# A change to a kernel

A Trainium2 kernel in raw Bass. Each change is traced through the code before it is run; then its result is given, and at the end why.

## The inputs

From the reference program:

~~~python
kernel_name = 'mk_prb_d2_jaxref_r8_5c1fb0'
~~~

The reference program's inputs, by name, type and shape:

~~~text
L0_attn_x: float32 [16, 256, 128]
L0_attn_q_w: float32 [128, 128]
L0_attn_q_b: float32 [128]
L0_attn_k_w: float32 [128, 128]
L0_attn_k_b: float32 [128]
L0_attn_v_w: float32 [128, 128]
L0_attn_v_b: float32 [128]
L0_attn_out_w: float32 [128, 128]
L0_attn_out_b: float32 [128]
L0_attn_proj: float32 [32, 8]
L0_attn_gamma: float32 [128]
L0_attn_beta: float32 [128]
L0_ffn_wqkv: float32 [2, 128, 1536]
L0_ffn_q_scale: float32 [2, 64]
L0_ffn_k_scale: float32 [2, 64]
L0_ffn_wo: float32 [2, 512, 128]
L0_ffn_ln_g: float32 [2, 128]
L0_ffn_ln_b: float32 [2, 128]
L0_ffn_w1: float32 [2, 128, 682]
L0_ffn_b1: float32 [2, 682]
L0_ffn_w2: float32 [2, 341, 128]
L0_ffn_b2: float32 [2, 128]
L1_attn_Wk: float32 [128, 128]
L1_attn_bk: float32 [128]
L1_attn_Wq: float32 [128, 128]
L1_attn_bq: float32 [128]
L1_attn_Wv: float32 [128, 128]
L1_attn_bv: float32 [128]
L1_attn_Wo: float32 [128, 128]
L1_attn_bo: float32 [128]
L1_ffn_Wr: float32 [128, 8]
L1_ffn_rb: float32 [8]
L1_ffn_W1: float32 [8, 128, 256]
L1_ffn_W2: float32 [8, 256, 128]
L1_ffn_W3: float32 [8, 128, 256]
L1_ffn_Ws1: float32 [128, 256]
L1_ffn_Ws2: float32 [256, 128]
L1_ffn_Ws3: float32 [128, 256]
~~~

## The kernel

This version passes the check below. Parts that the changes do not touch are left out, as marked.

~~~python
from contextlib import ExitStack
import numpy as np
import concourse.bass as bass
from concourse import mybir
ALU = mybir.AluOpType
ACT = mybir.ActivationFunctionType
AX = mybir.AxisListType
F32 = mybir.dt.float32
BF16 = mybir.dt.bfloat16
I32 = mybir.dt.int32
P = 128
BATCHES, SEQ, D = 16, 256, 128
G = 2
T = G * SEQ
TT = T // P
TURNS = BATCHES // G
FH, FD, FM = 16, 8, 32
LH, LD, WIN, DEPTH = 8, 64, 64, 2
INNER = LH * LD
HID = int(D * 4 * 2 / 3)
HC = [(0, 128), (128, 128), (256, HID - 256)]
AH, AD = 16, 8
EX, EH = 8, 256
NEG = -1e30
LSPAN = 192 + 128
HALF = LD // 2
PAIRS = [(qk, g) for g in range(2) for qk in range(2)]
COUNTS = {
# ... lines 29 to 47 stand in the diff
    "moe_h": 18, "result": 1,
    "vec_step": 1, "route_d": 1, "moe_base": 1,
    "loc_rot": 16, "favor_done": 1, "pool_step": 2, "att_rest": 1, "att_part3": 1, "moe_xw": 8,
    "stack_in": 26 * 16, "nm_out": 16, "nm_in": 32,
}
def consts():
# ... lines 54 to 57 left out
    c["ident4"] = np.tile(np.eye(P), (1, 4)).astype(b)
# ... lines 59 to 105 left out
def build(nc, w, x, out):
    with ExitStack() as ctx:
        def sb(name, shape, dt=F32):
            return ctx.enter_context(nc.sbuf_tensor(name, shape, dt))
        bank = [ctx.enter_context(nc.psum_tensor(f"bank{i}", [P, 512], F32)) for i in range(8)]
        sem = {n: ctx.enter_context(nc.semaphore(n)) for n in COUNTS}
# ... lines 112 to 117 left out
        W = {}
# ... lines 119 to 135 left out
        x1 = sb("x1", [P, TT, D])
# ... lines 137 to 139 left out
        xnT = sb("xnT", [P, T])
# ... lines 141 to 146 left out
        phi = sb("phi", [P, 8, T])
        fp = sb("fp", [P, 4, 384])
        ftm = sb("ftm", [P, TT, D])
        ftT = sb("ftT", [P, T])
        res = sb("res", [P, TT, D])
        lsq = sb("lsq", [P, 2, T])
        lc = sb("lc", [P, 8, T])
        ls = sb("ls", [P, 2, T])
        lr3 = sb("lr3", [P, TT, 8, 16], BF16)
# ... lines 156 to 163 stand in the diff
        csq = lsq[:, 0, :]
        gate = ls
        glu_gates = [ls[:, 0, :], ls[:, 1, :], lsq[:, 1, :]]
        hid = fqs[:, 0:3, :]
        xn2T = sb("xn2T", [P, T])
# ... lines 169 to 171 left out
        parts = sb("parts", [P, 2, 3, T], BF16)
# ... lines 173 to 176 left out
        lp = [fpt[i][:, 0:LSPAN] for i in range(8)]
        QPART, KPART = (0, 0, 1, 1, 0, 2), (0, 1, 0, 1, 2, 0)
        STACK = AD * len(QPART)
# ... lines 180 to 186 stand in the diff
        amx = sb("amx", [P, TT, AH])
        anm = sb("anm", [P, TT, 2, AH], BF16)
        anmT = sb("anmT", [2 * AH, T], BF16)
        apr = [x[:, 4 + i, :] for x in (phi, lc) for i in range(4)]
# ... lines 191 to 197 stand in the diff
        FAVOR_AT = {(0, "sums"): 0, (0, "rT"): 1, (0, "rb", 0): 2, (0, "rb", 2): 3,
                    (0, "mean"): 4, (0, "var"): 5, (0, "gain"): 6, (1, "sums"): 7}
        FAVOR_PV = {(0, "rT"): 0, (0, "rb", 0): 1, (0, "rb", 2): 2, (0, "nmT"): 3,
                    (0, "var"): 4, (0, "gain"): 5, (0, "out"): 6, (1, "nmT"): 7}
# ... lines 202 to 218 stand in the diff
            last_in[i] = (freed_by, count, ahead)
        def favor_jobs(*slot):
            if slot in FAVOR_AT:
                quad = FAVOR_AT[slot]
                if quad % 4 == 0:
                    job("favor_pv", quad // 4, "favor_att", quad // 4 + 1)
                for n in range(4 * quad, 4 * quad + 4):
# ... lines 226 to 232 left out
        for l in range(DEPTH):
# ... lines 234 to 239 left out
            for j in range(TT - 1):
                job("loc_v", TT * l + j, "loc_v", TT * l + j + 1)
            job("loc_sum", l, "loc_sum", l + 1)
            job("loc_v", TT * l + TT - 1, "loc_v", TT * l + TT)
            favor_jobs(l, "sums")
            job("loc_rT", l, "loc_rT", l + 1)
            favor_jobs(l, "rT")
            for p in range(4):
                job("loc_rb", 4 * l + p, "loc_qk", 8 * l + 2 * p + 2)
# ... lines 249 to 258 stand in the diff
                if l == 1 and n == 2:
                    job("favor_out", 0, "favor_res", 1)
                if n >= 1:
                    job("loc_den", k - 1, "loc_rec", k)
                    job("loc_pv", k - 1, "loc_o", k)
# ... lines 264 to 324 left out
        def bank_of(name, k=0):
            return bank[AT[name, k][0]]
        def counters(eng, it):
            def now(name, count):
                return COUNTS[name] * (it + 1) + count
            def prior(name, count=None):
                return COUNTS[name] * it + (COUNTS[name] if count is None else count)
            def freed(name, k=0):
                i, before, ahead = AT[name, k]
                by, count, turn = before if before else last_in[i]
                turn += it - ahead - (0 if before else 1)
                return sem[by], max(COUNTS[by] * (turn + 1) + count, 1)
            return now, prior, freed
        @block.sync
        def _(sp):
# ... lines 340 to 346 left out
            for it in range(TURNS):
                now, prior, freed = counters(sp, it)
                sp.wait_ge(sem["loc_sT_ps"], now("loc_sT_ps", 32))
# ... lines 350 to 364 left out
                sp.wait_ge(sem["att_nmT"], now("att_nmT", 1))
# ... lines 366 to 372 left out
                sp.wait_ge(sem["result"], now("result", 1))
# ... lines 374 to 377 left out
        def _(pool):
# ... lines 379 to 385 left out
            for it in range(TURNS):
                now, prior, freed = counters(pool, it)
# ... lines 388 to 390 left out
                        pool.wait_ge(sem["loc_c"], now("loc_c", 2 * m + 2))
# ... lines 392 to 409 left out
                    pool.wait_ge(sem["moe_w"], now("moe_w", q))
# ... lines 411 to 414 left out
        def _(pe):
# ... lines 416 to 436 left out
            def turn_input(it):
                now, prior, freed = counters(pe, it)
# ... lines 439 to 441 left out
            def favor_queries(it):
                now, prior, freed = counters(pe, it)
                pe.wait_ge(sem["xnT"], now("xnT", 1))
# ... lines 445 to 448 left out
            def favor_values(it):
                now, prior, freed = counters(pe, it)
# ... lines 451 to 459 left out
            for it in range(TURNS):
                now, prior, freed = counters(pe, it)
# ... lines 462 to 487 left out
                def favor_pv(quad):
# ... lines 489 to 491 left out
                        pe.wait_ge(sem["favor_v"], now("favor_v", 1))
                    o = bank_of("favor_pv", b)
                    pe.wait_ge(sem["favor_p"], now("favor_p", 4 * quad + 4))
                    for kt, (p0, q0) in enumerate(((0, 0), (SEQ, P))):
                        for den in range(2):
                            for k in range(4):
                                v = W["ones8"][:, c, :] if den else avz[:, 2 * b + kt, 4 * c + k, :]
                                last = mm(o[32 * k:32 * k + 32, den * SEQ + q0:(den + 1) * SEQ], v,
                                          fpt[(4 * quad + k) % 8][:, p0:p0 + SEQ - q0],
                                          start=(c == 0 and kt == 0 and not den), stop=(c == 3 and kt == 1),
                                          skip_group_check=True)
                    last.then_inc(sem["favor_pv"], 1)
                def favor_heads(*slot):
                    if slot in FAVOR_AT:
                        favor_score(FAVOR_AT[slot])
                    if slot in FAVOR_PV:
                        favor_pv(FAVOR_PV[slot])
# ... lines 509 to 516 left out
                for l in range(DEPTH):
# ... lines 518 to 521 left out
                        pe.wait_ge(sem["loc_sq"], now("loc_sq", 8 * l + 4 * g + 4))
# ... lines 523 to 547 left out
                    pe.wait_ge(*freed("loc_sum", l))
                    pe.wait_ge(sem["loc_ss"], now("loc_ss", l + 1))
# ... lines 550 to 555 left out
                    pe.wait_ge(*freed("loc_rT", l))
                    o = bank_of("loc_rT", l).bitcast(BF16)
                    pe.wait_ge(sem["loc_rs"], now("loc_rs", l + 1))
# ... lines 559 to 564 left out
                    pe.wait_ge(sem["loc_rT"], now("loc_rT", l + 1))
                    for p in range(4):
                        pe.wait_ge(*freed("loc_rb", 4 * l + p))
                        o = bank_of("loc_rb", 4 * l + p)
                        mm(o[:], W["headrow"][:, p, :], lrT[:], start=True, stop=True).then_inc(sem["loc_rb_ps"], 1)
                        favor_heads(l, "rb", p)
                    for g in range(2):
                        k = 8 * l + 4 * g
                        pe.wait_ge(sem["loc_qk"], now("loc_qk", 8 * l + 4 * g + 4))
                        for i in range(4):
                            pe.wait_ge(*freed("loc_max", k + i))
                            mm(bank_of("loc_max", k + i)[:], W["ident4"][:, 0:P], W["winmask"][:], start=True, stop=False,
                               skip_group_check=True)
                        for bt in range(TT):
                            b, t = divmod(bt, 2)
                            q0, c0 = b * SEQ + t * P, bt * P
                            for ab in range(2):
                                c = 2 * g + ab
                                for u in range(1 + t):
                                    k0, m = (b * SEQ + (u + 1) * WIN, WIN) if t else (q0, P)
                                    for i in range(4):
                                        r = slice(32 * i, 32 * i + 32)
                                        ins = mm(bank_of("loc_max", k + i)[u * WIN:u * WIN + m, c0:c0 + P],
                                                 lc[r, c, q0 + u * WIN:q0 + u * WIN + m], lc[r, 4 + c, k0:k0 + P],
# ... lines 589 to 605 stand in the diff
                            mm(bank_of("loc_sT", 4 * k + i)[:, 0:LSPAN], W["ident4"][:, 0:P], W["bandmask"][:],
                               start=True, stop=False, skip_group_check=True)
                        spans = ((0, 0, 192), (192, P, P))
                        for ab in range(2):
                            c = 2 * g + ab
                            for kt, (c0, q0, nq) in enumerate(spans):
                                for i in range(4):
                                    r = slice(32 * i, 32 * i + 32)
# ... lines 614 to 630 stand in the diff
                        for kt, (c0, q0, nq) in enumerate(spans):
                            for i in range(4):
                                last = mm(bank_of("loc_den", k)[32 * i:32 * i + 32, q0:q0 + nq], ones32[:],
                                          lp[4 * (k % 2) + i][:, c0:c0 + nq], start=(kt == 0), stop=(kt == 1),
                                          skip_group_check=True)
                        last.then_inc(sem["loc_den"], 1)
                        pe.wait_ge(*freed("loc_pv", k))
                        pe.wait_ge(sem["loc_v"], now("loc_v", TT * (l + 1)))
                        for ab in range(2):
                            for kt, (c0, q0, nq) in enumerate(spans):
                                for i in range(4):
                                    d0 = (4 * g + i) * LD + ab * HALF
                                    last = mm(bank_of("loc_pv", k)[32 * i:32 * i + 32, ab * SEQ + q0:ab * SEQ + q0 + nq],
                                              lv[:, 2 * b + kt, d0:d0 + HALF], lp[4 * (k % 2) + i][:, c0:c0 + nq],
                                              start=(ab == 0 and kt == 0), stop=(kt == 1), skip_group_check=True)
# ... lines 646 to 651 stand in the diff
                            favor_project()
                        if n >= 1:
                            loc_pv(k - 1)
# ... lines 655 to 661 stand in the diff
                        last.then_inc(sem["loc_wo_ps"], 1)
                    if l == 0:
                        favor_heads(l, "mean")
# ... lines 665 to 727 left out
                    else:
                        for j in range(TT):
                            mm(o[:, j * P:(j + 1) * P], xB[:, j * P:(j + 1) * P], I[:], start=(j == 0), stop=False,
                               skip_group_check=True)
# ... lines 732 to 754 left out
                pe.wait_ge(*freed("att_v"))
# ... lines 756 to 760 left out
                def expert_gate(q):
                    for i in range(2):
                        n = 2 * q + i
                        pe.wait_ge(*freed("moe_g", n))
                        mm(bank_of("moe_g", n)[:], W["mw3"][:, ORDER[q], i * P:(i + 1) * P], xn2T[:],
                           start=True, stop=True).then_inc(sem["moe_g_ps"], 1)
# ... lines 767 to 773 stand in the diff
                        pe.wait_ge(sem["moe_xw"], now("moe_xw", q))
                    for i in range(2):
                        n = 2 * q + i
                        pe.wait_ge(*freed("moe_u", n))
                        mm(bank_of("moe_u", n)[:], W["mw1"][:, ORDER[q], i * P:(i + 1) * P], xw[q % 2] if q else xn2T[:],
                           start=True, stop=True).then_inc(sem["moe_u_ps"], 1)
                def expert_out(q):
                    if q == 0:
                        pe.wait_ge(*freed("final"))
# ... lines 783 to 789 left out
                def att_max(pair):
# ... lines 791 to 794 left out
                    for qt in range(2):
                        for odd in range(2):
                            o = bank_of("att_max", 2 * pair + odd)
                            r = slice(64 * odd, 64 * odd + STACK)
                            ins = mm(o[:, qt * SEQ:(qt + 1) * SEQ], qst[r, hh, t + qt * P:t + qt * P + P],
                                     kst[r, hh, t:t + SEQ], start=True, stop=True)
                            if qt == 1:
                                ins.then_inc(sem["att_max_ps"], 1)
# ... lines 803 to 810 left out
                pe.wait_ge(*freed("route_T"))
# ... lines 812 to 843 left out
                def att_sT(pair):
# ... lines 845 to 848 left out
                    for kt in range(2):
                        for odd in range(2):
                            o = bank_of("att_sT", 2 * pair + odd)
                            r = slice(64 * odd, 64 * odd + STACK + 2)
                            ins = mm(o[:, kt * SEQ:(kt + 1) * SEQ], kst[r, hh, t + kt * P:t + kt * P + P],
# ... lines 854 to 856 left out
                def att_pv(quad):
# ... lines 858 to 860 left out
                        pe.wait_ge(sem["att_v"], now("att_v", 1))
                    o = bank_of("att_pv", b)
                    pe.wait_ge(sem["att_p"], now("att_p", 4 * quad + 4))
                    for kt in range(2):
                        for den in range(2):
                            for j in range(4):
                                v = W["ones8"][:, i, :] if den else avz[:, 2 * b + kt, 4 * i + j, :]
                                last = mm(o[32 * j:32 * j + 32, den * SEQ:(den + 1) * SEQ], v,
                                          apr[(4 * quad + j) % 8][:, kt * SEQ:(kt + 1) * SEQ],
                                          start=(i == 0 and kt == 0 and not den), stop=(i == 3 and kt == 1),
                                          skip_group_check=True)
# ... lines 872 to 877 left out
                def att_project(b):
                    pe.wait_ge(sem["att_o"], now("att_o", b + 1))
                    for j in (2 * b, 2 * b + 1):
                        t = slice(j * P, (j + 1) * P)
                        last = mm(bank_of("final")[:, t], ftT[:, t], W["aw"][:, 3, :], start=False, stop=True,
                                  skip_group_check=True)
# ... lines 884 to 894 left out
        def _(act):
            A = nc.scalar.activation
            act.wait_ge(prep, 14)
            act.wait_ge(started, 6)
            def shifted(src, name, k):
                A(hT[0:64, :, 0:SEQ], src[0:64, :].rearrange("p (b t) -> p b t", b=G), ACT.Copy).then_inc(sem[name], 1)
                A(hT[64:P, :, 1:SEQ + 1], src[64:P, :].rearrange("p (b t) -> p b t", b=G), ACT.Copy).then_inc(sem[name], 1)
            def turn_input(it):
                now, prior, freed = counters(act, it)
                act.wait_ge(sem["xnT_ps"], now("xnT_ps", 1))
                act.wait_ge(sem["x1"], prior("x1"))
                A(xnT[:], bank_of("xnT")[:], ACT.Copy).then_inc(sem["xnT"], 1)
                shifted(bank_of("xnT"), "hT", 0)
                for i in range(2):
                    act.wait_ge(sem["favor_qk_ps"], now("favor_qk_ps", i + 1))
                    A(fqk[:, i, :], bank_of("favor_qk", i)[:], ACT.Identity, bias=fbias[:, i:i + 1],
                            scale=FD ** -0.5).then_inc(sem["favor_qk"], 1)
                for i in range(2):
# ... lines 913 to 919 stand in the diff
                now, prior, freed = counters(act, it)
                for l in range(DEPTH):
                    for c in range(8):
                        n = 8 * l + c
                        act.wait_ge(sem["loc_c"], now("loc_c", n + 1))
                        if c >= 4:
                            act.wait_ge(sem["loc_ss_ps"], now("loc_ss_ps", 2 * l + 1))
                        A(sq4[c % 4], bank_of("loc_raw", n)[:], ACT.Square).then_inc(sem["loc_sq"], 1)
                        if l == 0 and c % 4 == 1:
                            if c == 1:
                                act.wait_ge(sem["att_pv"], prior("att_pv"))
                            for i in range(c - 1, c + 3):
                                act.wait_ge(sem["favor_map_ps"], now("favor_map_ps", i + 1))
                                A(phi[:, i, :], bank_of("favor_map", i)[:], ACT.Exp, bias=phibias[:, 0:1]).then_inc(
                                    sem["favor_phi"], 1)
                    act.wait_ge(sem["loc_ss_ps"], now("loc_ss_ps", 2 * l + 2))
                    A(lsq[:, 0, :], bank_of("loc_ss", l)[:], ACT.Copy).then_inc(sem["loc_ss"], 1)
                    for j in range(TT):
                        n = TT * l + j
                        act.wait_ge(sem["loc_v_ps"], now("loc_v_ps", n + 1))
                        if l:
                            act.wait_ge(sem["loc_pv"], now("loc_pv", 4))
# ... lines 942 to 950 stand in the diff
                        A(lp[k % 8], bank_of("loc_sT", k)[:, 0:LSPAN], ACT.Exp).then_inc(sem["loc_p"], 1)
                    for b in range(G):
                        t = slice(b * SEQ, (b + 1) * SEQ)
                        act.wait_ge(sem["loc_x"], now("loc_x", 2 * l + b + 1))
                        A(hT[0:64, b, 0:SEQ], xB[0:64, t], ACT.Copy).then_inc(sem["glu_h"], 1)
                        A(hT[64:P, b, 1:SEQ + 1], xB[64:P, t], ACT.Copy).then_inc(sem["glu_h"], 1)
                    if l == 0:
                        act.wait_ge(sem["glu_cen"], now("glu_cen", l + 1))
                        A(csq, cen[:], ACT.Square).then_inc(sem["glu_sq"], 1)
# ... lines 960 to 966 left out
                    else:
                        act.wait_ge(sem["glu_cen_ps"], now("glu_cen_ps", 1))
                        A(csq, bank_of("glu_cen")[:], ACT.Square).then_inc(sem["glu_sq"], 1)
                        act.wait_ge(sem["glu_rb_ps"], now("glu_rb_ps", 2))
                        A(cen[:], bank_of("glu_rb", 1)[:], ACT.Copy).then_inc(sem["glu_gain"], 1)
# ... lines 972 to 979 left out
                A(xn2T[:], bank_of("xn2T")[:], ACT.Copy).then_inc(sem["xn2T"], 1)
# ... lines 981 to 985 left out
                act.wait_ge(sem["stack_in"], prior("stack_in"))
                A(parts[:, :, 0, :], aqk, ACT.Copy).then_inc(sem["att_part1"], 1)
                act.wait_ge(sem["route_d"], now("route_d", 1))
                A(rsm[:, 4:6, :], rsm[:, 2:4, :], ACT.Exp).then_inc(sem["route_exp"], 1)
                act.wait_ge(sem["att_rest"], now("att_rest", 1))
                A(parts[:, :, 1, :], arest, ACT.Copy).then_inc(sem["att_part2"], 1)
                def gates(q):
                    for n in (2 * q, 2 * q + 1):
# ... lines 994 to 996 left out
                        A(silu[:, n % 2, :], bank_of("moe_g", n)[:], ACT.Silu).then_inc(sem["moe_silu"], 1)
                def widen(q):
                    act.wait_ge(sem["moe_w_ps"], now("moe_w_ps", q))
                    if q >= 3:
                        act.wait_ge(sem["moe_xw"], now("moe_xw", q - 2))
# ... lines 1002 to 1008 stand in the diff
                    widen(q)
                    gates(q)
                    if q == EX:
                        act.wait_ge(sem["att_nmT_ps"], now("att_nmT_ps", 1))
                        act.wait_ge(sem["nm_out"], prior("nm_out"))
                        A(anmT[:], bank_of("att_nmT")[0:2 * AH, 0:256].bitcast(BF16), ACT.Copy).then_inc(sem["att_nmT"], 1)
                for k in range(G * AH):
# ... lines 1016 to 1018 left out
                    A(apr[k % 8], bank_of("att_sT", k)[:], ACT.Exp).then_inc(sem["att_p"], 1)
# ... lines 1020 to 1022 left out
        def _(dve):
# ... lines 1024 to 1027 left out
            def made(ins):
                done[0] += 1
                ins.then_inc(prep, 1)
# ... lines 1031 to 1036 left out
            for l in range(DEPTH):
                for qk in range(2):
                    for i, (trig, half) in enumerate(((0, 0), (1, 1), (0, 1), (1, 0))):
                        ins = V.tensor_scalar(rot[:, l, qk, i, :], W["rotary"][:, 2 * qk + trig, :],
# ... lines 1041 to 1053 left out
            for g in range(2):
                ins = V.tensor_copy(w1s[:, 1, g * HID:(g + 1) * HID], bank[1 + g][:, 0:HID])
            made(ins)
            step = [0]
            def link(ins):
                step[0] += 1
                ins.then_inc(sem["vec_step"], 1)
                dve.wait_ge(sem["vec_step"], COUNTS["vec_step"] + step[0])
# ... lines 1062 to 1071 left out
            def moments(src):
                for j in range(TT):
                    ins = V.bn_stats(st[:, j, :], src[:, j, :])
                link(ins)
                V.tensor_copy(rt[:, 0:1], W["ident"][:, 0:1])
                for j in range(TT):
                    ins = V.bn_aggr(mv[:, j, :], st[:, j, :])
                link(ins)
            def scale(src, dst, at):
                for j in range(TT):
                    ins = V.tensor_scalar(dst[:, j, :], src[:, j, :], mv[:, j, 0:1], rs[:, at + j:at + j + 1],
                                          ALU.subtract, ALU.mult)
                return ins
            def norm(src, dst, eps):
# ... lines 1086 to 1089 left out
            def by_row(i):
                return W["rows"][:, i, :].unsqueeze(1).broadcast_to([P, TT, D])
            def turn_input(it):
                now, prior, freed = counters(dve, it)
# ... lines 1094 to 1097 left out
            for it in range(TURNS):
                now, prior, freed = counters(dve, it)
                def favor_out(b):
# ... lines 1101 to 1105 left out
                def favor_heads(*slot):
                    if slot in FAVOR_AT:
                        quad = FAVOR_AT[slot]
                        if quad >= 2:
                            dve.wait_ge(sem["favor_pv"], now("favor_pv", quad - 1))
                        for n in range(4 * quad, 4 * quad + 4):
                            dve.wait_ge(sem["favor_score_ps"], now("favor_score_ps", n + 1))
                            V.tensor_tensor(fpt[n % 8], bank_of("favor_score", n)[:, 0:384], W["causal"][:],
                                            ALU.mult).then_inc(sem["favor_p"], 1)
                for l in range(DEPTH):
                    for p, (qk, g) in enumerate(PAIRS):
# ... lines 1117 to 1122 left out
                        if p == 0:
                            if l:
                                dve.wait_ge(sem["loc_sT_ps"], now("loc_sT_ps", 16))
                            else:
                                dve.wait_ge(sem["att_pv"], prior("att_pv"))
# ... lines 1128 to 1130 left out
                        V.tensor_tensor(part[1], raw[0], tab(3), ALU.mult).then_inc(sem["loc_c"], 1)
                        dve.wait_ge(sem["loc_raw_ps"], now("loc_raw_ps", 2 * m + 2))
                        V.tensor_tensor(part[0], raw[1], tab(1), ALU.mult)
                        V.tensor_tensor(v3(lc[:, c + 1, :]), raw[1], tab(2), ALU.mult).then_inc(sem["loc_c"], 1)
                        if m == 0:
                            dve.wait_ge(sem["favor_v_ps"], now("favor_v_ps", 1))
                            dve.wait_ge(sem["att_pv"], prior("att_pv"))
                            for j in range(TT):
                                z = avz[:, j, :, :].rearrange("p h e -> p (h e)")
                                for i in range(4):
                                    ins = V.tensor_tensor(
# ... lines 1142 to 1144 left out
                            ins.then_inc(sem["favor_v"], 1)
                    dve.wait_ge(sem["loc_sum_ps"], now("loc_sum_ps", l + 1))
                    V.tensor_scalar(ra[:, 0:64], bank_of("loc_sum", l)[:, 0:64], 1e-24, None, ALU.max).then_inc(sem["loc_sum"], 1)
                    dve.wait_ge(sem["loc_sum"], now("loc_sum", l + 1))
# ... lines 1149 to 1153 left out
                    link(V.tensor_copy(lr3[:, :, 1, :], rest))
                    V.tensor_tensor(lr3[:, :, 2, :], rest, lr3[:, :, 1, :], ALU.subtract).then_inc(sem["loc_rs"], 1)
                    favor_heads(l, "sums")
                    favor_heads(l, "rT")
                    for p, (qk, g) in enumerate(PAIRS):
                        m = 4 * l + p
                        dve.wait_ge(sem["loc_rb_ps"], now("loc_rb_ps", m + 1))
                        for c in (4 * qk + 2 * g, 4 * qk + 2 * g + 1):
                            dve.wait_ge(sem["loc_rot"], now("loc_rot", 2 * m + c % 2 + 1))
# ... lines 1163 to 1183 stand in the diff
                        dve.wait_ge(sem["loc_pv"], now("loc_pv", k + 1))
                        V.tensor_tensor(loT[:, 2 * g:2 * g + 2, b * SEQ:(b + 1) * SEQ],
                                        bank_of("loc_pv", k)[:].rearrange("p (a t) -> p a t", a=2),
                                        lrec[:, k % 2, :].unsqueeze(1).broadcast_to([P, 2, SEQ]),
                                        ALU.mult).then_inc(sem["loc_o"], 1)
                        if k == 5:
                            dve.wait_ge(sem["favor_out_ps"], now("favor_out_ps", 1))
                            dve.wait_ge(stored, it * 16 + 16)
                            V.tensor_tensor(res[:], bank_of("favor_out")[:].rearrange("p (t d) -> p t d", t=TT), xn[:],
                                                  ALU.add).then_inc(sem["favor_res"], 1)
                            dve.wait_ge(sem["favor_res"], now("favor_res", 1))
                            link(V.tensor_tensor(res[:], res[:], by_row(1), ALU.add))
                    for b in range(G):
                        n, t = 2 * l + b, slice(b * SEQ, (b + 1) * SEQ)
                        dve.wait_ge(sem["loc_wo_ps"], now("loc_wo_ps", n + 1))
                        V.tensor_tensor(xB[:, t], bank_of("loc_wo", n)[:, 0:SEQ], (xB if l else xnT)[:, t],
                                        ALU.add).then_inc(sem["loc_x"], 1)
                    if l == 0:
                        dve.wait_ge(sem["glu_mean_ps"], now("glu_mean_ps", l + 1))
                        dve.wait_ge(sem["glu_h"], now("glu_h", 4))
                        V.tensor_tensor(cen[:].rearrange("p (b t) -> p b t", b=G), hT[:, :, 0:SEQ],
                                              bank_of("glu_mean", l)[:].rearrange("p (b t) -> p b t", b=G),
                                              ALU.subtract).then_inc(sem["glu_cen"], 1)
# ... lines 1207 to 1211 left out
                    V.tensor_scalar(ra[:, 0:TT], bank_of("glu_var", l)[:, 0:TT], 1e-5, None, ALU.add).then_inc(sem["glu_var"], 1)
# ... lines 1213 to 1215 left out
                    if l:
                        dve.wait_ge(sem["glu_rs"], now("glu_rs", 2))
                        scale(res, res, TT).then_inc(sem["favor_norm"], 1)
                    if l == 0:
# ... lines 1220 to 1222 left out
                        for c, (r0, m) in enumerate(HC):
# ... lines 1224 to 1226 left out
                            V.scalar_tensor_tensor(hid[0:m, c, :], bank_of("glu_a", n)[0:m, :],
                                                         b1s[0:m, 6 * l + 2 * c:6 * l + 2 * c + 1],
                                                         gate[0:m, n % 2, :], ALU.add, ALU.mult).then_inc(sem["glu_hid"], 1)
# ... lines 1230 to 1262 left out
                dve.wait_ge(sem["x1"], now("x1", 1))
# ... lines 1264 to 1266 left out
                wide = lambda a: a.unsqueeze(2).broadcast_to([P, TT, EX])
                rank = W["rank"][:].unsqueeze(1).broadcast_to([P, TT, EX])
                logits, choice, one, two, tmp, wf = R[0], R[1], R[2], R[3], R[4], R[5]
                V.tensor_scalar(logits, bank_of("route")[:, 0:TT * EX].rearrange("p (t e) -> p t e", t=TT),
                                      D ** -0.5, None, ALU.mult).then_inc(sem["route_l"], 1)
# ... lines 1272 to 1286 left out
                V.tensor_tensor(rsm[:, 3, :], rsm[:, 7, :], rsm[:, 0, :], ALU.subtract).then_inc(sem["route_d"], 1)
                dve.wait_ge(sem["att_v_ps"], now("att_v_ps", 1))
                for j in range(TT):
                    z = avz[:, j, :, :].rearrange("p h e -> p (h e)")
                    for i in range(4):
                        ins = V.tensor_tensor(
# ... lines 1293 to 1295 left out
                ins.then_inc(sem["att_v"], 1)
                dve.wait_ge(sem["att_part1"], now("att_part1", 1))
                V.tensor_tensor(arest, aqk, parts[:, :, 0, :], ALU.subtract).then_inc(sem["att_rest"], 1)
# ... lines 1299 to 1309 left out
                link(V.tensor_tensor(rest, wf, wf3[:, :, 0, :], ALU.subtract))
                link(V.tensor_copy(wf3[:, :, 1, :], rest))
                V.tensor_tensor(wf3[:, :, 2, :], rest, wf3[:, :, 1, :], ALU.subtract).then_inc(sem["route_w"], 1)
                def expert_hidden(q):
                    for n in (2 * q, 2 * q + 1):
                        dve.wait_ge(sem["moe_u_ps"], now("moe_u_ps", n + 1))
                        dve.wait_ge(sem["moe_silu"], now("moe_silu", n + 1))
                        if q >= 2:
                            dve.wait_ge(sem["moe_out_ps"], now("moe_out_ps", q - 1))
# ... lines 1319 to 1325 stand in the diff
                            b, h = divmod(n, AH)
                            dve.wait_ge(sem["att_max_ps"], now("att_max_ps", n + 1))
                            V.tensor_reduce(amx[:, 2 * b:2 * b + 2, h],
                                            bank_of("att_max", n)[:].rearrange("p (t k) -> p t k", t=2),
                                            AX.X, ALU.max).then_inc(sem["att_mx"], 1)
                for q in range(1, EX):
# ... lines 1332 to 1337 left out
                V.scalar_tensor_tensor(anm[:, :, 1, :], amx[:], -1.0, anm[:, :, 0, :], ALU.mult,
                                       ALU.subtract).then_inc(sem["att_nm"], 1)
                expert_hidden(EX)
                if it + 1 < TURNS:
                    turn_input(it + 1)
                for b in range(G):
                    t = slice(b * SEQ, (b + 1) * SEQ)
                    dve.wait_ge(sem["att_pv"], now("att_pv", 4 * (b + 1)))
                    V.reciprocal(ftm[:].rearrange("p t d -> p (t d)")[:, t], bank_of("att_pv", b)[:, SEQ:2 * SEQ]).then_inc(sem["att_rec"], 1)
                    dve.wait_ge(sem["att_rec"], now("att_rec", b + 1))
                    V.tensor_tensor(ftT[:, t], bank_of("att_pv", b)[:, 0:SEQ], ftm[:].rearrange("p t d -> p (t d)")[:, t],
# ... lines 1349 to 1355 stand in the diff
    import concourse.bacc as _bacc
    from concourse.bass_utils import run_bass_kernel_spmd as _run
    f = {n: np.asarray(a) for n, a in inputs.items()}
    def g(n):
        return f[n]
    def spread(v):
        return np.broadcast_to(v, (P,) + v.shape)
# ... lines 1363 to 1420 left out
~~~

## The check

Each version is built for the chip and then run in the instruction-level simulator with its race detector on. The run must end, and the outputs must be finite and agree with the reference within bounds. A version can fail by a data race, a semaphore race, a deadlock, NaN or inf, wrong values, a read of memory that it has not written, or a refusal by the build. The simulator fills memory that was never written with NaN and refuses most reads of bytes that still belong to an earlier tile.

## Change 1, to the kernel above

~~~diff
--- before.py
+++ after.py
@@ -29,19 +29,19 @@
     "xnT_ps": 1, "favor_qk_ps": 2, "favor_map_ps": 8, "favor_v_ps": 1, "favor_score_ps": 32,
     "favor_pv": 8, "favor_out_ps": 1,
     "loc_raw_ps": 16, "loc_ss_ps": 4, "loc_sum_ps": 2, "loc_rT_ps": 2, "loc_rb_ps": 8, "loc_v_ps": 8,
-    "loc_max_ps": 16, "loc_nmT_ps": 2, "loc_sT_ps": 32, "loc_den": 8, "loc_pv": 8, "loc_wo_ps": 4,
+    "loc_max_ps": 16, "loc_nmT_ps": 4, "loc_sT_ps": 32, "loc_den": 8, "loc_pv": 8, "loc_wo_ps": 4,
     "glu_mean_ps": 1, "glu_cen_ps": 1, "glu_var_ps": 2, "glu_rb_ps": 2, "glu_a_ps": 6, "glu_g_ps": 6, "glu_out_ps": 2,
     "xn2T_ps": 1, "att_qk_ps": 2, "att_v_ps": 1, "att_max_ps": 32, "att_nmT_ps": 1, "att_sT_ps": 32,
     "att_pv": 8, "route_ps": 1, "moe_g_ps": 18, "moe_u_ps": 18, "moe_out_ps": 9,
     "route_T_ps": 1, "moe_w_ps": 8,
     "final_ps": 1,
     "x_kept": 1, "xnT": 1, "hT": 4, "favor_qk": 2, "favor_sq": 2, "favor_phi": 8,
-    "loc_sq": 16, "loc_ss": 2, "loc_rT": 2, "loc_v": 8, "loc_nmT": 2, "loc_p": 32,
+    "loc_sq": 16, "loc_ss": 2, "loc_rT": 2, "loc_v": 8, "loc_nmT": 4, "loc_p": 32,
     "glu_h": 8, "glu_sq": 2, "glu_gain": 1, "glu_gate": 6,
     "xn2T": 1, "att_qk": 2, "att_part1": 1, "att_part2": 1, "att_nmT": 1, "att_p": 32, "route_exp": 1, "moe_silu": 18,
     "route_T": 1, "moe_w": 8,
     "xn": 1, "favor_v": 1, "favor_p": 32, "favor_att": 2, "favor_res": 1, "favor_norm": 1,
-    "loc_c": 16, "loc_sum": 2, "loc_rs": 2, "loc_qk": 16, "loc_mx": 16, "loc_nm": 2,
+    "loc_c": 16, "loc_sum": 2, "loc_rs": 2, "loc_qk": 16, "loc_mx": 16, "loc_nm": 4,
     "loc_rec": 8, "loc_o": 8, "loc_x": 4,
     "glu_cen": 1, "glu_var": 2, "glu_rs": 2, "glu_hn": 1, "glu_gs": 3, "glu_as": 3, "glu_hid": 6, "glu_x": 1,
     "x1": 1, "xn2": 1, "att_v": 1, "att_rec": 2, "att_mx": 32, "att_nm": 1, "att_o": 2, "route_l": 1, "route_w": 1,
@@ -156,8 +156,8 @@
         lrT = sb("lrT", [48, T], BF16)
         lv = sb("lv", [P, TT, INNER])
         lmx = sb("lmx", [P, TT, 4, 2])
-        lnm = sb("lnm", [P, TT, 4, 32], BF16)
-        lnmT = sb("lnmT", [P, T], BF16)
+        lnm = sb("lnm", [P, 2, TT, 4, 32], BF16)
+        lnmT = sb("lnmT", [P, 2, T], BF16)
         loT = mh
         xB = sb("xB", [P, T])
         cen = sb("cen", [P, T])
@@ -180,7 +180,7 @@
         PLACES = [[(w_, st_, g) for g in range(len(QPART)) for w_, (st_, at) in enumerate(((qst, QPART), (kst, KPART)))
                    if at[g] == level] for level in range(3)]
         wf3 = sb("wf3", [P, TT, 3, EX], BF16)
-        wT = sb("wT", [3 * EX, T], BF16)
+        wT = lrT[0:3 * EX, :]
         wide_w = [lsq[:, 0, :], lsq[:, 1, :]]
         xw = [xnT[:], xB[:]]
         avz = sb("avz", [P, TT, AH, 32])
@@ -191,7 +191,6 @@
         route = sb("route", [P, 10, TT * EX])
         rsm = sb("rsm", [P, 8, TT])
         silu = sb("silu", [P, 2, T])
-        moe = sb("moe", [P, TT, D])
         sq4 = [lsq[:, 0, :], lsq[:, 1, :], silu[:, 0, :], silu[:, 1, :]]
         dnm = nc.dram_tensor("dnm", [2, AH, T], BF16, kind="Internal").ap()
         block = ctx.enter_context(nc.Block())
@@ -202,17 +201,17 @@
         ORDER = [EX] + list(range(EX))
         MAX_AT = {3: ((), (0,), (1, 2)), 4: ((3,), (4,), (5,)), 5: ((6,), (7,), (8,)),
                   6: ((9,), (10,), (11,)), 7: ((12,), (13,), (14, 15))}
-        RINGS = {"short": range(0, 6), "long": range(6, 8), "quad": range(0, 4), "norm": range(4, 8),
+        RINGS = {"short": range(0, 6), "long": range(6, 8), "quad": range(0, 4), "norm": range(4, 8), "wide": [4, 5, 6, 0], "wide1": [4, 5, 7, 0],
                  "five": range(0, 5), "seven": [0, 1, 2, 3, 4, 6, 7], "acc": range(5, 6)}
         RING_OF = {"favor_pv": "long", "att_pv": "long", "loc_ss": "long",
                    "loc_sT": "quad", "loc_wo": "quad", "loc_den": "norm", "final": "acc",
                    "route_T": "seven", "moe_g": "seven", "moe_w": "seven", "moe_u": "seven", "att_max": "seven",
-                   "att_nmT": "seven", "xnT": "five", "favor_qk": "five", "favor_v": "acc", "att_v": "acc", "att_sT": "five", "loc_pv": "norm", "favor_out": "norm"}
+                   "att_nmT": "seven", "xnT": "five", "favor_qk": "five", "favor_v": "acc", "att_v": "acc", "att_sT": "five", "loc_pv": "norm", "loc_nmT": "norm", "favor_out": "norm"}
         turns_of = {n: 0 for n in RINGS}
         LONG = [("glu_var", 1), ("glu_rb", 1)]
         last_in, first_in, AT = {}, {}, {}
         def job(name, k, freed_by, count, ahead=0):
-            ring = "long" if (name, k) in LONG else RING_OF[name] if name in RING_OF else "short"
+            ring = ("quad", "wide", "quad", "wide1")[k // 4] if name == "loc_max" else "long" if (name, k) in LONG else RING_OF[name] if name in RING_OF else "short"
             i = RINGS[ring][turns_of[ring] % len(RINGS[ring])]
             turns_of[ring] += 1
             AT[name, k] = (i, last_in[i] if i in last_in else None, ahead)
@@ -249,10 +248,12 @@
                 favor_jobs(l, "rb", p)
             for g in range(2):
                 for i in range(4):
-                    job("loc_max", 8 * l + 4 * g + i, "loc_mx", 8 * l + 4 * g + i + 1)
-            job("loc_nmT", l, "loc_nmT", l + 1)
+                    job("loc_max", 8 * l + 4 * g + i, "loc_mx", 8 * l + 4 * g + (i if g == 0 else (i + 1) % 4) + 1)
+            job("loc_nmT", 2 * l, "loc_nmT", 2 * l + 1)
             for n in range(5):
                 k = 4 * l + n
+                if n == 2:
+                    job("loc_nmT", 2 * l + 1, "loc_nmT", 2 * l + 2)
                 if n < 4:
                     for i in range(4):
                         job("loc_sT", 4 * k + i, "loc_p", 4 * k + i + 1)
@@ -589,17 +590,20 @@
                                                  start=False, stop=(ab == 1), skip_group_check=True)
                                         if bt == TT - 1 and ab == 1 and u == 1:
                                             ins.then_inc(sem["loc_max_ps"], 1)
-                    favor_heads(l, "nmT")
-                    pe.wait_ge(*freed("loc_nmT", l))
-                    o = bank_of("loc_nmT", l).bitcast(BF16)
-                    pe.wait_ge(sem["loc_nm"], now("loc_nm", l + 1))
-                    for j in range(TT):
-                        last = nc.tensor.transpose(o[:, j * P:(j + 1) * P],
-                                                   lnm[:, j, :, :].rearrange("p i s -> p (i s)"),
-                                                   W["ident4"][:, 0:P])
-                    last.then_inc(sem["loc_nmT_ps"], 1)
+                        if g == 0:
+                            favor_heads(l, "nmT")
+                    def maxima_rows(g):
+                        pe.wait_ge(*freed("loc_nmT", 2 * l + g))
+                        o = bank_of("loc_nmT", 2 * l + g).bitcast(BF16)
+                        pe.wait_ge(sem["loc_nm"], now("loc_nm", 2 * l + g + 1))
+                        for j in range(TT):
+                            last = nc.tensor.transpose(o[:, j * P:(j + 1) * P],
+                                                       lnm[:, g, j, :, :].rearrange("p i s -> p (i s)"),
+                                                       W["ident4"][:, 0:P])
+                        last.then_inc(sem["loc_nmT_ps"], 1)
+                    maxima_rows(0)
                     def loc_sT(k):
-                        b, g = divmod(k % 4, 2)
+                        g, b = divmod(k % 4, 2)
                         t = b * SEQ
                         for i in range(4):
                             pe.wait_ge(*freed("loc_sT", 4 * k + i))
@@ -614,17 +618,17 @@
                                     mm(bank_of("loc_sT", 4 * k + i)[:, c0:c0 + nq],
                                        lc[r, 4 + c, t + kt * P:t + kt * P + P], lc[r, c, t + q0:t + q0 + nq],
                                        start=False, stop=False, skip_group_check=True)
-                        if k % 4 == 0:
-                            pe.wait_ge(sem["loc_nmT"], now("loc_nmT", l + 1))
+                        if k % 2 == 0:
+                            pe.wait_ge(sem["loc_nmT"], now("loc_nmT", 2 * l + g + 1))
                         for kt, (c0, q0, nq) in enumerate(spans):
                             for i in range(4):
                                 r = slice(32 * i, 32 * i + 32)
-                                ins = mm(bank_of("loc_sT", 4 * k + i)[:, c0:c0 + nq], W["nmrow"][r, g, :],
-                                         lnmT[r, t + q0:t + q0 + nq], start=False, stop=True, skip_group_check=True)
+                                ins = mm(bank_of("loc_sT", 4 * k + i)[:, c0:c0 + nq], W["nmrow"][r, 0, :],
+                                         lnmT[r, g, t + q0:t + q0 + nq], start=False, stop=True, skip_group_check=True)
                                 if kt == 1:
                                     ins.then_inc(sem["loc_sT_ps"], 1)
                     def loc_pv(k):
-                        b, g = divmod(k % 4, 2)
+                        g, b = divmod(k % 4, 2)
                         pe.wait_ge(*freed("loc_den", k))
                         pe.wait_ge(sem["loc_p"], now("loc_p", 4 * k + 4))
                         spans = ((0, 0, 192), (192, P, P))
@@ -646,6 +650,8 @@
                         last.then_inc(sem["loc_pv"], 1)
                     for n in range(5):
                         k = 4 * l + n
+                        if n == 2:
+                            maxima_rows(1)
                         if n < 4:
                             loc_sT(k)
                         if l == 1 and n == 2:
@@ -655,7 +661,7 @@
                     for b in range(G):
                         n = 2 * l + b
                         pe.wait_ge(*freed("loc_wo", n))
-                        pe.wait_ge(sem["loc_o"], now("loc_o", 2 * n + 2))
+                        pe.wait_ge(sem["loc_o"], now("loc_o", 4 * l + 3 + b))
                         for c in range(4):
                             last = mm(bank_of("loc_wo", n)[:, 0:SEQ], W["wo"][:, l, c, :],
                                       loT[:, c, b * SEQ:(b + 1) * SEQ], start=(c == 0), stop=(c == 3))
@@ -767,7 +773,7 @@
                 def expert_weight(q):
                     pe.wait_ge(*freed("moe_w", q))
                     pe.wait_ge(sem["route_T"], now("route_T", 1))
-                    mm(bank_of("moe_w", q)[:], W["pick"][:, ORDER[q]:ORDER[q] + 1].broadcast_to([3 * EX, P]), wT[:],
+                    mm(bank_of("moe_w", q)[:], W["pick"][:, ORDER[q]:ORDER[q] + 1].broadcast_to([3 * EX, P]), wT,
                        start=True, stop=True).then_inc(sem["moe_w_ps"], 1)
                 def expert_unit(q):
                     if q:
@@ -913,7 +919,7 @@
                     act.wait_ge(sem["favor_qk"], now("favor_qk", i + 1))
                     A(fsq[:, i, :], fqk[:, i, :], ACT.Square).then_inc(sem["favor_sq"], 1)
                 act.wait_ge(x_in_sem, it * 16 + 16)
-                act.wait_ge(sem["moe_base"], prior("moe_base"))
+                act.wait_ge(sem["result"], prior("result"))
                 A(x1[:], x_in[:], ACT.Copy).then_inc(sem["x_kept"], 1)
             turn_input(0)
             for it in range(TURNS):
@@ -942,9 +948,12 @@
                         A(lv[:, j, :], bank_of("loc_v", n)[:], ACT.Copy).then_inc(sem["loc_v"], 1)
                     act.wait_ge(sem["loc_rT_ps"], now("loc_rT_ps", l + 1))
                     A(lrT[:], bank_of("loc_rT", l)[0:48, 0:256].bitcast(BF16), ACT.Copy).then_inc(sem["loc_rT"], 1)
-                    act.wait_ge(sem["loc_nmT_ps"], now("loc_nmT_ps", l + 1))
-                    A(lnmT[:], bank_of("loc_nmT", l)[:, 0:256].bitcast(BF16), ACT.Copy).then_inc(sem["loc_nmT"], 1)
                     for k in range(16 * l, 16 * l + 16):
+                        if k % 8 == 0:
+                            g = k // 8 % 2
+                            act.wait_ge(sem["loc_nmT_ps"], now("loc_nmT_ps", 2 * l + g + 1))
+                            A(lnmT[:, g, :], bank_of("loc_nmT", 2 * l + g)[:, 0:256].bitcast(BF16), ACT.Copy).then_inc(
+                                sem["loc_nmT"], 1)
                         act.wait_ge(sem["loc_sT_ps"], now("loc_sT_ps", k + 1))
                         if k >= 8:
                             act.wait_ge(sem["loc_pv"], now("loc_pv", k // 4 - 1))
@@ -1002,7 +1011,7 @@
                     A(wide_w[q % 2], bank_of("moe_w", q)[:], ACT.Copy).then_inc(sem["moe_w"], 1)
                 gates(0)
                 act.wait_ge(sem["route_T_ps"], now("route_T_ps", 1))
-                A(wT[:], bank_of("route_T")[0:3 * EX, 0:256].bitcast(BF16), ACT.Copy).then_inc(sem["route_T"], 1)
+                A(wT, bank_of("route_T")[0:3 * EX, 0:256].bitcast(BF16), ACT.Copy).then_inc(sem["route_T"], 1)
                 widen(1)
                 gates(1)
                 for q in range(2, EX + 1):
@@ -1163,21 +1172,21 @@
                             V.tensor_tensor(lc[:, c, :], lc[:, c, :], bank_of("loc_rb", m)[:], ALU.mult).then_inc(sem["loc_qk"], 1)
                         favor_heads(l, "rb", p)
                     for g in range(2):
-                        for h in range(4 * g, 4 * g + 4):
+                        for i in range(4) if g == 0 else (3, 0, 1, 2):
+                            h = 4 * g + i
                             dve.wait_ge(sem["loc_max_ps"], now("loc_max_ps", 8 * l + h + 1))
-                            V.tensor_reduce(lmx[:, :, h % 4, g], bank_of("loc_max", 8 * l + h)[:].rearrange("p (j k) -> p j k", j=TT),
+                            V.tensor_reduce(lmx[:, :, i, g], bank_of("loc_max", 8 * l + h)[:].rearrange("p (j k) -> p j k", j=TT),
                                             AX.X, ALU.max).then_inc(sem["loc_mx"], 1)
-                    dve.wait_ge(sem["loc_mx"], now("loc_mx", 8 * (l + 1)))
-                    mx = lmx[:].rearrange("p j i g -> p (j i) g")
-                    hi, lo = [lnm[:].rearrange("p j i s -> p (j i) s")[:, :, s:s + 4:2] for s in range(2)]
-                    link(V.tensor_scalar(hi, mx, -1.0, None, ALU.mult))
-                    ins = V.scalar_tensor_tensor(lo, mx, -1.0, hi, ALU.mult, ALU.subtract)
-                    ins.then_inc(sem["loc_nm"], 1)
+                        dve.wait_ge(sem["loc_mx"], now("loc_mx", 8 * l + 4 * g + 4))
+                        mx = lmx[:].rearrange("p j i g -> p (j i) g")[:, :, g]
+                        hi, lo = [lnm[:, g].rearrange("p j i s -> p (j i) s")[:, :, s] for s in range(2)]
+                        link(V.tensor_scalar(hi, mx, -1.0, None, ALU.mult))
+                        V.scalar_tensor_tensor(lo, mx, -1.0, hi, ALU.mult, ALU.subtract).then_inc(sem["loc_nm"], 1)
                     dve.wait_ge(sem["favor_pv"], now("favor_pv", 4 * l + 4))
                     favor_out(l)
                     for n in range(4):
                         k = 4 * l + n
-                        b, g = divmod(n, 2)
+                        g, b = divmod(n, 2)
                         dve.wait_ge(sem["loc_den"], now("loc_den", k + 1))
                         V.reciprocal(lrec[:, k % 2, :], bank_of("loc_den", k)[:, 0:SEQ]).then_inc(sem["loc_rec"], 1)
                         dve.wait_ge(sem["loc_rec"], now("loc_rec", k + 1))
@@ -1319,7 +1328,7 @@
                         V.tensor_tensor(mh[:, n % 4, :], bank_of("moe_u", n)[:], silu[:, n % 2, :],
                                         ALU.mult).then_inc(sem["moe_h"], 1)
                 expert_hidden(0)
-                V.tensor_tensor(moe[:], x1[:], by_row(5), ALU.add).then_inc(sem["moe_base"], 1)
+                V.tensor_tensor(x1[:], x1[:], by_row(5), ALU.add).then_inc(sem["moe_base"], 1)
                 def att_reduces(q, part):
                     for pair in MAX_AT[q][part] if q in MAX_AT else ():
                         for n in (2 * pair, 2 * pair + 1):
@@ -1349,7 +1358,7 @@
                                     ALU.mult).then_inc(sem["att_o"], 1)
                 dve.wait_ge(sem["final_ps"], now("final_ps", 1))
                 dve.wait_ge(sem["moe_base"], now("moe_base", 1))
-                V.tensor_tensor(res[:], moe[:], bank_of("final")[:].rearrange("p (t d) -> p t d", t=TT),
+                V.tensor_tensor(res[:], x1[:], bank_of("final")[:].rearrange("p (t d) -> p t d", t=TT),
                                       ALU.add).then_inc(sem["result"], 1)
 _WEIGHTS = None
 def kernel(**inputs):
~~~

### Trace

1. Hunks in order.
- COUNTS: `loc_nmT_ps`, `loc_nmT`, `loc_nm` go from 2 to 4.
- `lnm` becomes [P,2,TT,4,32], `lnmT` [P,2,T].
- `wT` becomes `lrT[0:24,:]`; `moe` is dropped.
- Rings "wide" [4,5,6,0] and "wide1" [4,5,7,0] are added; `loc_nmT` joins "norm"; `loc_max` uses quad/wide/quad/wide1.
- Jobs: new `loc_max` release counts; two `loc_nmT` jobs per layer, the second at n == 2.
- PE: `favor_heads(l,"nmT")` moves between the groups; `maxima_rows(g)`; `loc_sT` and `loc_pv` decode (g,b) instead of (b,g); `nmrow[r,0]`; `loc_wo` waits 4l+3+b.
- ACT: x1 copy waits `result`; `lnmT` copied per g at k%8 == 0; wT operand.
- DVE: maxima order (3,0,1,2) for g=1, `loc_nm` per g, (g,b) decode, x1 updated in place, result reads x1.

2. Counts. `maxima_rows` runs for g=0,1 over two layers: 4 increments of `loc_nmT_ps`. ACT copies at k=0,8,16,24: `k // 8 % 2` gives g=0,1,0,1, waits 1,2,3,4. DVE posts `loc_nm` four times; PE waits 2l+g+1. PE waits `loc_nmT` at k=0,2,4,6 for 1,2,3,4. All agree with 4.

3. Do the `loc_max` release counts match DVE's order? g=0: i=0..3 gives 8l+1..8l+4, in order. g=1: DVE reads 3,0,1,2, so those are increments 5,6,7,8. The job gives `(i + 1) % 4 + 1`: i=3 gives 1, i=0 gives 2, i=1 gives 3, i=2 gives 4, plus 4. They match. For i=3 DVE waits `loc_max_ps` 8l+8; PE posts in order of i, so all four matmul groups are complete. The self-wait `8 * l + 4 * g + 4` covers every reduce before `mx` is read.

4. Banks, layer 0. The printed long ring has `loc_ss`, `favor_pv`, the two LONG names and `att_pv`. With `loc_ss` 0 first, it takes bank 6 and `favor_pv` 0 takes 7; the exact lines of the first job are left out. "quad": `loc_max` 0-3 in 0-3. "wide": 4,5,6,0, which avoids 7, where `favor_pv` 0 sits. Bank 0 for g=1 i=3 waits `loc_mx` 1, which DVE can post from g=0 alone. No cycle. Even were the guess on 6 and 7 swapped, the wait would name whatever job was last there.

5. Norm ring, layer 0: nmT0 4, den0 5, pv0 6, nmT1 7, den1 4, pv1 5, den2 6, pv2 7, den3 4, pv3 5. nmT0 waits `loc_mx` 6; den0 waits 7; pv0 waits 8. nmT1 in bank 7 waits `favor_att` 1. Can DVE get there? `favor_out(0)` comes after both `loc_nm` and `favor_pv` 4; PE posts the fourth `favor_pv` between the groups, before `maxima_rows(0)`. DVE does not need `loc_den` before `favor_out`. It closes.

6. Layer 1. Quad used 4+16+2 = 22, so `loc_max` 8-11 sit in 2,3,0,1. "wide1" 4,5,7,0: bank 0 now holds loc_max 10, so g=1 i=3 waits `loc_mx` 11, again a g=0 reduce. `favor_pv` 1 sits in 6 and wide1 skips 6. Norm starts at index 10: nmT2 6, den4 7, pv4 4, nmT3 5, favor_out 6, den5 7, pv5 4, den6 5, pv6 6, den7 7, pv7 4. nmT2 waits `favor_att` 2. DVE's `favor_out(1)` needs `favor_pv` 8, posted in the g == 0 branch, and g=1 maxima, which PE issues before `maxima_rows(0)`. No cycle. pv6 waits `favor_res` 1, which DVE posts at k == 5 after `loc_pv(5)` and `favor_project`, both issued earlier on PE. Good.

7. Does the short ring shift break anything later? It loses 9 jobs per layer: 3 mod 6 after layer 0, 18 ≡ 0 after both. Every short job waits for the bank's own last job, and distances inside the ring are unchanged. Jobs in lines 264 to 324 are left out; nothing printed holds a short bank across a full ring.

8. ACT at k=8 waits `loc_nmT_ps` 2; PE reaches `maxima_rows(1)` after `loc_sT(1)` and `loc_pv(0)`. `loc_pv(0)` needs `loc_p` 4, `loc_sT(2)` needs `loc_p` 8, and ACT posts both before k=8. PE then waits `loc_nmT` 2 before the nmrow matmuls, while the copy at k=8 precedes ACT's `loc_sT_ps` 9 wait. Ordered, not circular.

9. (g,b) decode. k=0..3 is (0,0),(0,1),(1,0),(1,1) on PE and DVE alike. lp slot `4 * (k % 2) + i` equals ACT's k%8. `loc_wo` for b=0 needs k=0 and 2: count 4l+3; for b=1, k=1 and 3: 4l+4. `4 * l + 3 + b` is right.

10. Values of `lnm`. Only columns s=0,1 are written for each g; `nmrow[r,0]` formerly served g=0, whose columns were 0 and 1 (`s:s+4:2`). Columns 2..31 are transposed and contracted too, so they must hold finite values. Columns 4..31 already needed that; the fill is in left-out lines. A whole-tile fill also covers the new half, but that line is unseen.

11. `lnm[:, g]` reuse: DVE's layer-1 write follows layer-1 `loc_max_ps`, which PE posts after its layer-0 transposes; the Trainium skill's TensorE page has matmuls completing in program order. `lnmT[:, g]` is rewritten after the next `loc_nmT_ps`, later than its PE readers likewise.

12. wT over lrT. ACT writes it after `route_T_ps`, later on PE than layer 1's `loc_rb` matmuls. The next lrT write waits for the next turn's `loc_rT_ps`, and ACT's `widen` has already waited for every `moe_w_ps`. The matmul operands are 24 partitions from 0 on both sides, legal.

13. x1 in place. Same element order for input and output on VectorE, at fp32 two-source 1× rate. `result` is preceded by `moe_base` wait, so the read sees the sum. ACT overwrites x1 only after `prior("result")`, i.e. turn it's result for turn it+1, and 0 for the first. Could that wait starve? In `turn_input` it comes last, after xnT, hT and favor_qk; DVE's `turn_input(it + 1)` precedes its final work, and nothing printed before `result` needs `x_kept`. The call site on ACT (1020 to 1022) is unseen; three lines after the exps fit a call after the loop. Inside the loop it would hang.

14. Space: +1024 (lnm) +1024 (lnmT) −1024 (wT) −2048 (moe) = −1024 bytes per partition.

15. Weighing. No fault is met. The riskiest new access is the bank-6 transpose `maxima_rows(0)` in layer 1 over the favor accumulator, closed by `pe.wait_ge(*freed("loc_nmT", 2 * l + g))` on `favor_att`. Remaining doubt lies in the unseen lnm fill and ACT's call site. The forecast is a pass.

Verdict before the run: it passes the check (chance of passing: 86 in 100).

### Result

The version passed the check. It also gave the right result on a Trainium2 chip.

## Why change 1 passed

A near version deadlocked:

~~~text
DeadlockException: Deadlock detected!
simulate(): machine quiescent with 52 timeline(s) still parked — deadlock:
  core 0 I-15569: parked on SemWait { wait: SyncWait { sync_type: semaphore, id: 114, ant_name: Some("loc_nmT_ps"), wait_mode: sem_ge_imm, wait_value: Some(7), wait_reg: None }, receive_overhead_ns: 8 }
  core 0 I-1856: parked on SemWait { wait: SyncWait { sync_type: semaphore, id: 169, ant_name: Some("favor_att"), wait_mode: sem_ge_imm, wait_value: Some(4), wait_reg: None }, receive_overhead_ns: 29 }
[cut]
~~~

From that version to this one:

~~~diff
--- before.py
+++ after.py
@@ -202,5 +202,5 @@
         MAX_AT = {3: ((), (0,), (1, 2)), 4: ((3,), (4,), (5,)), 5: ((6,), (7,), (8,)),
                   6: ((9,), (10,), (11,)), 7: ((12,), (13,), (14, 15))}
-        RINGS = {"short": range(0, 6), "long": range(6, 8), "quad": range(0, 4), "norm": range(4, 8), "wide": [4, 5, 6, 0],
+        RINGS = {"short": range(0, 6), "long": range(6, 8), "quad": range(0, 4), "norm": range(4, 8), "wide": [4, 5, 6, 0], "wide1": [4, 5, 7, 0],
                  "five": range(0, 5), "seven": [0, 1, 2, 3, 4, 6, 7], "acc": range(5, 6)}
         RING_OF = {"favor_pv": "long", "att_pv": "long", "loc_ss": "long",
@@ -212,5 +212,5 @@
         last_in, first_in, AT = {}, {}, {}
         def job(name, k, freed_by, count, ahead=0):
-            ring = ("quad", "wide")[k // 4 % 2] if name == "loc_max" else "long" if (name, k) in LONG else RING_OF[name] if name in RING_OF else "short"
+            ring = ("quad", "wide", "quad", "wide1")[k // 4] if name == "loc_max" else "long" if (name, k) in LONG else RING_OF[name] if name in RING_OF else "short"
             i = RINGS[ring][turns_of[ring] % len(RINGS[ring])]
             turns_of[ring] += 1
~~~

The easiest place to break is layer 1's second group of maxima, because `favor_pv` 1 is still open there. By the printed jobs it likely sits in bank 6; the first long job is left out. Its bank is freed by `favor_att` 2, which DVE posts, by the printed order, in `favor_out(l)`; the body of that function is left out. DVE gets there only after both groups' reductions, so after the second group's `loc_max_ps`.

The near version used "wide" [4, 5, 6, 0] in both layers, so `loc_max` 14 went to bank 6. Its `freed` wait is `favor_att` at 2·(0+1)+2 = 4 in the first turn, the value I-1856 is parked on, likely on PE. PE then never finishes the second group, DVE never reaches `favor_out(1)`, and `maxima_rows(0)` is not issued. I-15569 waits for `loc_nmT_ps` 4+3 = 7, layer 1's first transposes, likely on ACT. The DVE wait is in the cut part.

`"wide1": [4, 5, 7, 0]`, selected by `k // 4`, puts `loc_max` 14 in bank 7. Bank 6 is next taken by `loc_nmT` 2, issued after those maxima, where a wait for `favor_att` can be met. The rule comes from the code: a bank's release must not depend on work that PE issues after the wait.

The trace in hindsight. Step 6 decided it: "wide1 skips 6", and `favor_out(1)` needs the second group's maxima, which precede `maxima_rows(0)`. It never joined these into the cycle, and step 15 ranked the transpose above the maxima.

Step 4's closure, "the wait would name whatever job was last there", is false as protection: such a wait on `favor_att` is the near version's hang. Step 7's "distances inside the ring are unchanged" is false: nine short jobs leave each layer, between `loc_rb` and later short jobs.

Step 13's "0 for the first" is false: `prior("result")` is 1·0 + 1 = 1 in the first turn, a count that left-out lines must post before the turns begin. Steps 4, 5, 6, 7, 10 and 13 leaned on left-out lines. The pass settles the `lnm` fill and the `turn_input` call for this check.

To carry over. When jobs move to another ring of PSUM banks, check in every layer who holds each bank and whether its release needs work that the same engine issues after the wait. A wait that orders the reuse correctly can still close a cycle.
